# A change to a kernel

A Trainium2 kernel in raw Bass. Each change is traced through the code before it is run; then its result is given, and at the end why.

## The inputs

From the reference program:

~~~python
kernel_name = 'mk_vit_tower_postln_d2_tok_img768_r4_66b065'
~~~

The reference program's inputs, by name, type and shape:

~~~text
x: float32 [32, 3, 84, 84]
L0_tok_conv_w: float32 [192, 3, 16, 16]
L0_tok_conv_b: float32 [192]
L0_tok_pos_table: float32 [1024, 192]
L0_attn_Wq: float32 [192, 48]
L0_attn_Wkv: float32 [192, 384]
L0_attn_Wproj: float32 [192, 192]
L0_attn_bproj: float32 [192]
L0_ffn_Wg: float32 [192, 8]
L0_ffn_W1: float32 [8, 192, 768]
L0_ffn_b1: float32 [8, 768]
L0_ffn_W2: float32 [8, 768, 192]
L0_ffn_b2: float32 [8, 192]
L1_attn_Wq: float32 [192, 384]
L1_attn_Wk: float32 [192, 384]
L1_attn_Wv: float32 [192, 192]
L1_attn_lambda_p: float32 [12, 1, 1]
L1_attn_Wo: float32 [192, 192]
L1_attn_bo: float32 [192]
L1_ffn_Wg: float32 [8, 192]
L1_ffn_bg: float32 [8]
L1_ffn_Wqkv: float32 [576, 192]
L1_ffn_bqkv: float32 [576]
L1_ffn_Wproj: float32 [192, 192]
L1_ffn_bproj: float32 [192]
L1_ffn_A: float32 [8, 16, 192]
L1_ffn_ba: float32 [8, 16]
L1_ffn_Bm: float32 [8, 576, 16]
L1_ffn_bb: float32 [8, 576]
~~~

## The kernel

This version passes the check below. Parts that the changes do not touch are left out, as marked.

~~~python
from contextlib import ExitStack
import concourse.bass as bass
# ... lines 3 to 8 stand in the diff
AX = mybir.AxisListType
B, CIN, IMG, PATCH = 32, 3, 84, 16
SIDE = 32
NB = IMG // PATCH
N = NB * NB
T = B * N
C = 192
CA, CB = 128, C - 128
KP = CIN * PATCH * PATCH
KCH = KP // 128
TT = (T + 127) // 128
TP = TT * 128
PAIRS = (TT + 1) // 2
IG = 4
G = B // IG
GT = IG * N
HALF = T // 2
EPS = 1e-5
E, HID = 8, 768
HC = HID // 128
TOPK = 2
PICKS = TOPK * TT
NBLK = (TOPK * T - E) // 128 + E
NDYN = NBLK - E
THR = (T - 1) // 128
WBUF, XBUF, YBUF = 4, 4, 3
# ... lines 35 to 39 left out
KV = 2 * 128 + C
H1, D1 = 12, 16
HQ = 4
# ... lines 43 to 50 stand in the diff
       ("wqkv", 3 * C), ("wg2", E), ("wbm", 3 * C), ("wp2", C)]
W1B = [("wq1", 2 * C), ("wk1", 2 * C), ("wv1", C), ("wo1", C), ("wg2", E), ("wa2", 128), ("wqkv", 3 * C), ("wp2", C)]
def rows(t):
    return min(128, T - 128 * t)
def view(ap, dims):
    return bass.AP(tensor=ap.tensor, offset=ap.offset, ap=[list(ap.ap[0])] + [list(d) for d in dims])
def build(nc, io):
    with ExitStack() as ctx:
        def sb(name, shape, dt=F32, scope=ctx):
            return scope.enter_context(nc.sbuf_tensor(name, shape, dt))
        def sem(name):
            return ctx.enter_context(nc.semaphore(name))
        ps = ctx.enter_context(nc.psum_tensor("ps", [128, 8, 512], F32))
        consts = sb("consts", [128, sum(w for _, w in CONSTS)])
        w0a, w0b = (sb(n, [r, sum(w for _, w in cols)]) for n, r, cols in (("w0a", 128, W0A), ("w0b", CB + 1, W0B)))
        w1a, w1b = (sb(n, [r, sum(w for _, w in cols)]) for n, r, cols in (("w1a", 128, W1A), ("w1b", 104, W1B)))
        def col(pack, cols, name, r0=0, r1=None):
            at = 0
            for n, width in cols:
                if n == name:
                    return pack[r0:r1 if r1 else pack.shape[0], at:at + width]
                at += width
            raise KeyError(name)
        ident = col(consts, CONSTS, "ident")
        head_mask1 = col(consts, CONSTS, "mask1")
# ... lines 76 to 89 stand in the diff
        wo1a, wo1b = col(w1a, W1A, "wo1"), col(w1b, W1B, "wo1", 0, CB + 1)
        lam_raw = col(w1a, W1A, "lam")
        wg2b = col(w1b, W1B, "wg2", 0, CB + 1)
# ... lines 93 to 101 left out
        x_tok = sb("x_tok", [128, TT, C])
        h_tok = sb("h_tok", [128, TT, C])
# ... lines 104 to 107 left out
        xa = sb("xa", [CA, TP])
        xb = sb("xb", [CB + 1, TP])
        xpa = sb("xpa", [CA, 32 * B])
        xpb = sb("xpb", [104, 32 * B])
        gate_w = sb("gate_w", [128, 8, G, E])
# ... lines 113 to 131 left out
        with ExitStack() as moe:
            sb("below_wqk", [128, 2624], scope=moe)
            wqk_hi = sb("wqk_hi", [128, 4 * C], F32R, scope=moe)
            wqk_lo = sb("wqk_lo", [128, 4 * C], F32R, scope=moe)
            wqk_tail = sb("wqk_tail", [128, 4 * C], F32R, scope=moe)
# ... lines 137 to 145 left out
        ffn = ExitStack()
        w1t = sb("w1t", [128, WBUF, WCOLS], scope=ffn)
        w1u = sb("w1u", [TAILR, WBUF, HID], scope=ffn)
        with ExitStack() as first:
            pat = sb("pat", [128, KCH, T + C], scope=first)
# ... lines 151 to 174 stand in the diff
        hid = sb("hid", [128, 2, HID], scope=ffn)
        ys = sb("ys", [128, YBUF, C], scope=ffn)
        y2 = sb("y2", [128, TT, TOPK, C], scope=ffn)
# ... lines 178 to 186 left out
        wlate_in = sem("wlate_in")
        moec_in = sem("moec_in")
# ... lines 189 to 191 left out
        scattered = [sem(f"scattered{b}") for b in range(YBUF)]
        y2_in = [sem(f"y2_in{p}") for p in range(PAIRS)]
# ... lines 194 to 198 left out
        xT_ready = sem("xT_ready")
        xa_done, xb_done = sem("xa_done"), sem("xb_done")
# ... lines 201 to 209 left out
        summed = sem("summed")
        veps_ready, rstd_ready = sem("veps_ready"), sem("rstd_ready")
        x_ready = sem("x_ready")
        dve_chain = sem("dve_chain")
        x_cast, x_split, x_twice = sem("x_cast"), sem("x_split"), sem("x_twice")
        logits_ready, logits_read = sem("logits_ready"), sem("logits_read")
        shift_ready, gexp_ready, gates_ready = sem("shift_ready"), sem("gexp_ready"), sem("gates_ready")
        gT_ready, gT_done = sem("gT_ready"), sem("gT_done")
        gT_dve = sem("gT_dve")
# ... lines 219 to 225 stand in the diff
        y2_half = sem("y2_half")
        wqk_cast, wqk_split = sem("wqk_cast"), sem("wqk_split")
# ... lines 228 to 232 left out
        o1_ready, o1_done = sem("o1_ready"), sem("o1_done")
        ce_ready, ha_ready, ha_done, hw_done = sem("ce_ready"), sem("ha_ready"), sem("ha_done"), sem("hw_done")
# ... lines 235 to 240 stand in the diff
            whole = 512 // N
            cut = 512 - whole * N
            if j == 0:
                return [(view(dst[:, 0:1], [[32, whole], [1, N]]), view(src[:, 0:1], [[N, whole], [1, N]])),
                        (dst[:, 32 * whole:32 * whole + cut], src[:, whole * N:512])]
            rest = N - cut
            return [(dst[:, 32 * whole + cut:32 * whole + N], src[:, 0:rest]),
                    (view(dst[:, 32 * (whole + 1):32 * (whole + 1) + 1], [[32, B - whole - 1], [1, N]]),
                     view(src[:, rest:rest + 1], [[N, B - whole - 1], [1, N]]))]
# ... lines 250 to 258 left out
        XT_BANK, Y_BANK = [4, 5], [6, 7]
# ... lines 260 to 287 left out
        def _(sp):
            def load(dst, src, s):
                sp.dma_start(dst, src).then_inc(s, 16)
                return 16
# ... lines 292 to 308 left out
            for p in range(PAIRS):
                t0, t1 = 2 * p, min(2 * p + 2, TT)
                sp.wait_ge(x_ready, t1)
# ... lines 312 to 316 left out
            for j in range(E, NBLK):
                e = sp.value_load(blk_expert[0:1, j - E:j - E + 1], min_val=0, max_val=E - 1)
                load_block(j, e)
# ... lines 320 to 329 stand in the diff
            sp.wait_ge(out_sent, 16 * TT)
        @block.gpsimd
        def _(pool):
# ... lines 333 to 348 left out
            def rsqrt(layer):
                for pair in range(PAIRS):
                    ts = slice(2 * pair, min(2 * pair + 2, TT))
                    pool.wait_ge(veps_ready, PAIRS * layer + pair + 1)
                    pool.tensor_tensor(rstd[:, ts], veps[:, ts], neg_half[:, ts], ALU.pow).then_inc(rstd_ready, 1)
                    pool.wait_ge(rstd_ready, PAIRS * layer + pair + 1)
# ... lines 355 to 357 left out
            fill(v_bd[:, :, :, :], 0.0, vbd_zero)
            fill(p1[:, :, :, :, N:32], 0.0, vbd_zero)
# ... lines 360 to 370 stand in the diff
                    pool.wait_ge(xs_turned, j - XBUF + 1)
                pool.indirect_dma_start(xs[:, b, :], None, io["x_rows"], bass.IndirectOffsetOnAxis(from_row[:, j:j + 1], 0)).then_inc(gathered[b], 16)
            def scatter(j):
                b = j % YBUF
                pool.wait_ge(ys_done, j + 1)
                pool.indirect_dma_start(io["y_rows"], bass.IndirectOffsetOnAxis(to_row[:, j:j + 1], 0), ys[:, b, :], None).then_inc(scattered[b], 16)
            pool.wait_ge(rows_out, 16 * PAIRS)
            pool.wait_ge(from_ready, 1)
            for j in range(XBUF):
                gather(j)
            pool.wait_ge(to_ready, 1)
            for j in range(NBLK):
# ... lines 383 to 392 stand in the diff
            rsqrt(3)
        PREP = 11
# ... lines 395 to 398 left out
        def _(pe):
            def keep_busy(bank, n, width=128):
# ... lines 401 to 407 stand in the diff
                    if layer and t % 2 == 0:
                        keep_busy(spare[t // 2], 2)
                    if layer:
                        pe.wait_ge(x_ready, (layer - 1) * TT + t + 1)
                    else:
                        pe.wait_ge([x0_dve, x0_act][(t // 2) % 2], t // 4 + 1)
                    pe.transpose(ps[:, first + t // 4, at:at + n], x_tok[0:n, t, 0:CA], ident[0:n, 0:n])
                    pe.transpose(ps[0:CB, first + 2 + t // 4, at:at + n], x_tok[0:n, t, CA:C], ident[0:n, 0:n]).then_inc(xT_ready, 1)
# ... lines 416 to 425 left out
            for t in range(TT):
                pe.matmul(tok_bank(0, t), sel[:, 128 * t:128 * t + rows(t)], posb,
                          start=False, stop=True, skip_group_check=True).then_inc(conv_done, 1)
# ... lines 429 to 484 left out
            for t in range(TT):
# ... lines 486 to 490 left out
                    pe.wait_ge(o0_dve, 2)
                n = rows(t)
# ... lines 493 to 508 stand in the diff
                    pe.matmul(out, w_hi, x_hi[:, tok], start=True, stop=False)
                    pe.matmul(out, w_hi, x_lo[:, tok], start=False, stop=False)
                    pe.matmul(out, w_lo, x_hi[:, tok], start=False, stop=False)
                    pe.matmul(out, w_tail, xt_hi[:, tok], start=False, stop=False)
# ... lines 513 to 545 stand in the diff
                bank = XT_BANK[j % 2]
                pe.transpose(ps[:, bank, 0:128], xs[:, j % XBUF, 0:CA], ident)
                pe.transpose(ps[0:CB, bank, 128:256], xs[:, j % XBUF, CA:C], ident).then_inc(xs_turned, 1)
# ... lines 549 to 560 left out
            def block_out(j):
# ... lines 562 to 569 stand in the diff
                    mm = pe.matmul(ps[:, Y_BANK[use % 2], 0:C], hid[:, j % 2, 128 * k:128 * k + 128], w1t[:, b, HID + C * k:HID + C * k + C],
                                   start=(k == 0), stop=(k == HC - 1))
                mm.then_inc(y_ready, 1)
            def bias_out(p, use):
                pe.wait_ge(*Y_ENDS[use - 2])
# ... lines 575 to 581 left out
            for j in range(NBLK):
                if j + 2 < NBLK:
                    turn_rows(j + 2)
                if j + 1 < NBLK:
                    block_in(j + 1)
# ... lines 587 to 592 stand in the diff
                        mm = pe.matmul(ps[:, 4 + g // 2, 256 * (g % 2):256 * (g % 2) + C], padded(x, g), w,
                                       start=(start and n == 0 and g % 2 == 0), stop=(stop and n == len(terms) - 1), skip_group_check=True)
# ... lines 595 to 601 left out
            def attention(call, slots, wa, wb):
# ... lines 603 to 634 left out
                def project(t):
                    pe.wait_ge(o1_done, G * call + last_group(t) + 1)
                    if t >= 4 and t % 2 == 0:
                        pe.wait_ge(summed, PAIRS * (2 + call) + t // 2 - 1)
                    cols = slice(128 * t, 128 * t + rows(t))
                    out = ps[0:rows(t), PROJ_BANKS[t // 2], (t % 2) * C:(t % 2) * C + C]
                    pe.matmul(out, oa[:, cols], wa, start=True, stop=False)
                    pe.matmul(out, ob[:, cols], wb, start=False, stop=True).then_inc(proj_ready, 1)
# ... lines 643 to 656 left out
                for t in range(TT):
                    if last_group(t) + 4 > G + 2:
# ... lines 659 to 666 stand in the diff
            values(range(G), [(xpa, wv1a), (xpb[0:CB], wv1b)], True, True).then_inc(v_ready, 1)
            pe.wait_ge(wqk_split, 2)
            pe.wait_ge(x_split, 2)
            pe.wait_ge(x_twice, 1)
            for n_job, (kind, stack) in enumerate(QK_ORDER):
                at = (2 * C if kind == "k" else 0) + 128 * stack
                cols = slice(at, at + 128)
                if n_job >= 2:
                    pe.wait_ge(qk_act, n_job - 1)
                    pe.wait_ge(qk_dve, n_job - 1)
# ... lines 677 to 684 stand in the diff
            for g in range(G):
                pe.matmul(at_group(g, 0, C + E), padded(xpa, g), wvg2a, start=(g % 2 == 0), stop=False, skip_group_check=True)
                mm = pe.matmul(at_group(g, C, C + E), padded(xpb[0:CB + 1], g), wg2b, start=False, stop=True, skip_group_check=True)
            mm.then_inc(logits_ready, 1)
# ... lines 689 to 692 left out
            def first_term(n_job):
                c0, m = jobs[n_job]
                query_or_key(n_job, m, [(wqkva[:, c0:c0 + m], xpa)], True, False)
            def second_term(n_job):
                c0, m = jobs[n_job]
                query_or_key(n_job, m, [(wqkvb[:, c0:c0 + m], xpb)], False, False)
            def last_term(n_job):
                c0, m = jobs[n_job]
                query_or_key(n_job, m, [(wbm[:, c0:c0 + m], hwT)], False, True).then_inc(qk_ready, 1)
# ... lines 702 to 726 left out
        def _(act):
            def copy(out, in_):
# ... lines 729 to 739 stand in the diff
            act.wait_ge(conv_done, 4)
            copy(x_tok[:, 2:4, :], ps[:, 1, 0:2 * C]).then_inc(x0_act, 1)
            act.wait_ge(conv_done, 7)
            copy(x_tok[0:rows(6), 6, :], ps[0:rows(6), 3, 0:C]).then_inc(x0_act, 1)
            act.wait_ge(pool_set, PREP)
            channels_out(0, 4)
            for g in range(0, G, 2):
                act.wait_ge(kv_ready, g + 1)
                copy(k0[:, g, :], ps[:, g % 4, 0:256])
                for i in range(IG):
                    quad = slice(32 * i, 32 * i + 32)
                    ins = copy(v0[quad, g, i, :], ps[quad, g % 4, 256:KV])
                ins.then_inc(kv_act, 1)
            act.wait_ge(q0_ready, 2)
            for quad in (0, 2):
                ins = copy(*queries_out(quad))
            ins.then_inc(q0_act, 1)
            def a0T_out(r):
                act.wait_ge(a0T_ready, r + 1)
                copy(a0T[:, 4 * r:4 * r + 4, :], ps[:, 4 + r % 2, :]).then_inc(a0T_done, 1)
            for r in range(4):
                act.wait_ge(s0_ready, r + 1)
                for h in (2, 3):
                    ins = copy(*heads_out(h, r))
                ins.then_inc(s0_act, 1)
# ... lines 765 to 768 left out
            for half in range(2):
                act.wait_ge(o0_ready, half + 1)
                for out, in_ in reorder(2, half) + reorder(3, half):
                    ins = copy(out, in_)
                ins.then_inc(o0_act, 1)
# ... lines 774 to 780 stand in the diff
            gate_exp(0, TT)
            act.wait_ge(wlate_in, 32)
            copy(wqk_hi[:, :], wqk1a).then_inc(wqk_cast, 1)
            copy(wqk_tail[0:CB, :], wqk1b).then_inc(wqk_cast, 1)
            act.wait_ge(gT_ready, 1)
            copy(gatesT[:, 0:512], ps[0:E, 0, 0:512])
            copy(gatesT[:, 512:T], ps[0:E, 1, 0:T - 512]).then_inc(gT_done, 1)
            for j in range(NBLK):
# ... lines 789 to 791 left out
                z = view(ps[:, z_bank(j), 0:1], [[1, HID]])
                act.activation(hid[:, j % 2, :], z, ACT.Relu).then_inc(hid_done, 1)
# ... lines 794 to 800 stand in the diff
                    act.wait_ge(v_ready, call + 1)
# ... lines 802 to 807 left out
                for n_job, (kind, stack, m) in enumerate(kinds):
# ... lines 809 to 814 left out
                    if kind == "q":
                        copy(qT[0:m, stack, HALF:T], src).then_inc(qk_act, 1)
# ... lines 817 to 840 left out
            for n in range(2):
                act.wait_ge(ha_ready, n + 1)
                copy(adapted(n), ps[:, 2 + n, 0:HALF].rearrange("p (b n) -> p b n", n=N)).then_inc(ha_done, 1)
            act.wait_ge(gT_ready, 2)
            copy(xpb[96:104, 0:512], ps[0:E, 2, :]).then_inc(gT_done, 1)
            attention(1, [("q", 0, 128), ("k", 0, 128), ("kq", 1, 64)], 12)
        @block.vector
        def _(dve):
            links = [0]
            def link(ins):
                links[0] += 1
                ins.then_inc(dve_chain, 1)
                dve.wait_ge(dve_chain, links[0])
            def over(ap, n):
                return bass.AP(tensor=ap.tensor, offset=ap.offset, ap=[list(d) for d in ap.ap] + [[0, n]])
            dve.wait_ge(conv_done, 2)
            dve.tensor_copy(x_tok[:, 0:2, :], ps[:, 0, 0:2 * C]).then_inc(x0_dve, 1)
            dve.wait_ge(conv_done, 6)
# ... lines 859 to 865 stand in the diff
                        ins = dve.tensor_copy(out, in_)
                    ins.then_inc(xb_done, 1)
            dve.wait_ge(pool_set, PREP)
            channels_out(0, 4)
            for g in range(1, G, 2):
                dve.wait_ge(kv_ready, g + 1)
                dve.tensor_copy(k0[:, g, :], ps[:, g % 4, 0:256])
                for i in range(IG):
                    quad = slice(32 * i, 32 * i + 32)
                    ins = dve.tensor_copy(v0[quad, g, i, :], ps[quad, g % 4, 256:KV])
                ins.then_inc(kv_dve, 1)
            dve.wait_ge(q0_ready, 2)
            for quad in (1, 3):
                ins = dve.tensor_copy(*queries_out(quad))
            ins.then_inc(q0_dve, 1)
            def shift0(r):
                dve.wait_ge(s0_ready, r + 1)
                for h in (0, 1):
                    ins = dve.tensor_copy(*heads_out(h, r))
                ins.then_inc(s0_dve, 1)
# ... lines 886 to 904 left out
            def split_w1(e):
                dve.wait_ge(w1_cast, 2 * (e + 1))
                j = e % 2
                dve.tensor_tensor(w1_lo[:, j, :], w1_raw[:, 0, :], w1_hi[:, j, :].bitcast(F32), ALU.subtract).then_inc(w1_split, 1)
                low = w1_tail[CB:128, j, :]
                dve.tensor_tensor(low, w1_raw[CB:128, 1, :], low.bitcast(F32), ALU.subtract).then_inc(w1_split, 1)
            def split_w2(e):
                dve.wait_ge(w2_cast, 2 * (e + 1))
                j = e % 2
                dve.tensor_tensor(w2_lo[:, j], w2_raw[:, :, 0:CA], w2_hi[:, j].bitcast(F32), ALU.subtract).then_inc(w2_split, 1)
                dve.tensor_tensor(w2_tail[:, j, :, CB:2 * CB], w2_raw[:, :, CA:C], w2_tail[:, j, :, 0:CB].bitcast(F32), ALU.subtract).then_inc(w2_split, 1)
            for half in range(2):
                dve.wait_ge(o0_ready, half + 1)
                for out, in_ in reorder(0, half) + reorder(1, half):
                    ins = dve.tensor_copy(out, in_)
                ins.then_inc(o0_dve, 1)
            def stats_of(layer, pair, first, res):
# ... lines 922 to 931 stand in the diff
                                      res[0:n, t0:t1, :], ALU.add).then_inc(summed, 1)
                dve.wait_ge(summed, PAIRS * layer + pair + 1)
                for t in range(t0, t1):
                    ins = dve.bn_stats(stats[0:n, t, :], h_tok[0:n, t, :])
                link(ins)
                for t in range(t0, t1):
                    ins = dve.bn_aggr(mv[0:n, t, :], stats[0:n, t, :])
                link(ins)
                dve.tensor_scalar(veps[:, t0:t1], mv[:, t0:t1, 1], EPS, None, ALU.add).then_inc(veps_ready, 1)
            def normalized(layer, pair):
                dve.wait_ge(rstd_ready, PAIRS * layer + pair + 1)
                for t in range(2 * pair, min(2 * pair + 2, TT)):
                    n = rows(t)
                    dve.tensor_scalar(x_tok[0:n, t, :], h_tok[0:n, t, :], mv[0:n, t, 0:1], rstd[0:n, t:t + 1],
                                      ALU.subtract, ALU.mult).then_inc(x_ready, 1)
            def layernorm(layer, banks, res):
                for pair in range(PAIRS):
                    stats_of(layer, pair, banks[pair], res)
                    if pair >= 1:
# ... lines 951 to 960 stand in the diff
                S = lambda k: gate_s[:, k, 0:tiles]
                grid = view(iota8[:, 0:1], [[0, tiles], [1, E]])
                dve.wait_ge(logits_ready, n + 1)
                dve.tensor_copy(W(0), src).then_inc(logits_read, 1)
                dve.wait_ge(logits_read, n + 1)
                link(dve.tensor_reduce(S(0), W(0), AX.X, ALU.max))
                dve.tensor_tensor(W(1), W(0), over(S(0), E), ALU.subtract).then_inc(shift_ready, 1)
                for pick in range(2):
                    src, top, hot = W(0) if pick == 0 else W(5), S(pick), W(3 + pick)
                    if pick:
                        link(dve.scalar_tensor_tensor(W(5), W(3), -3.0e38, W(0), ALU.mult, ALU.add))
                        link(dve.tensor_reduce(S(1), W(5), AX.X, ALU.max))
                    link(dve.tensor_tensor(W(6), src, over(top, E), ALU.is_equal))
                    link(dve.tensor_tensor(W(7), W(6), grid, ALU.mult))
# ... lines 975 to 995 stand in the diff
            link(dve.tensor_tensor(places[:, 1], rank, places[:, 0], ALU.add))
            link(dve.tensor_tensor(picked[:, :, :, :], hot, view(places[:, 1, 0, 0:1], [[0, TOPK], [1, TT * E]]).rearrange("p k (t e) -> p k t e", e=E), ALU.mult))
            link(dve.tensor_reduce(pick_at[:, 0, :].rearrange("p (k t) -> p k t", k=TOPK), picked[:, :, :, :], AX.X, ALU.add))
# ... lines 999 to 1023 stand in the diff
                wait(dve, z_ready, j - 1)
# ... lines 1025 to 1029 left out
            for j in range(NBLK):
                if j + 2 < NBLK:
                    turned(j + 2)
                use = y_uses(j)
# ... lines 1034 to 1040 stand in the diff
                    n = rows(t0)
                    dve.wait_ge(y_ready, use + 2)
                    dve.tensor_tensor(x_tok[0:n, t0:t1, :], ps[0:n, Y_BANK[(use + 1) % 2], 0:(t1 - t0) * C].rearrange("p (t c) -> p t c", c=C),
# ... lines 1044 to 1050 stand in the diff
            dve.tensor_tensor(dense(x_lo[:, :]), unpadded(xpa), dense(x_hi[:, :].bitcast(F32)), ALU.subtract).then_inc(x_split, 1)
            dve.wait_ge(lam_ready, 1)
# ... lines 1053 to 1055 left out
            def attention(call, kinds, two_sets):
                def values_out():
                    dve.wait_ge(v_ready, call + 1)
                    for i in (0, 1):
                        for h in range(HQ):
                            src = view(ps[32 * i:32 * i + 32, 4, 16 * h:16 * h + 1], [[256, G], [64, 3], [1, 16]])
                            dst = view(v_bd[32 * h:32 * h + 32, i, 0, 16 * h:16 * h + 1], [[IG * C, G], [64, 3], [1, 16]])
                            ins = dve.tensor_copy(dst, src)
                    ins.then_inc(v_dve, 1)
# ... lines 1065 to 1134 left out
def kernel(**inputs):
# ... lines 1136 to 1142 left out
    row = np.arange(128)
    at = np.arange(NB) * SIDE // NB
# ... lines 1145 to 1186 left out
    everywhere = lambda v: [(0, np.broadcast_to(np.asarray(v, np.float32).reshape(1, -1), (128, np.size(v))))]
    e_of, blk = np.arange(E), np.arange(NBLK)
    first_id = np.concatenate([T * k + 128 * np.arange(TT) for k in range(TOPK)])
# ... lines 1190 to 1198 stand in the diff
    wt = np.concatenate([w1[:, :CA], w2.reshape(E, HC, 128, C).transpose(0, 2, 1, 3).reshape(E, 128, HC * C)], axis=2)
    wu = np.concatenate([w1[:, CA:], a["L0_ffn_b1"][:, None], np.zeros((E, TAILR - CB - 1, HID), np.float32)], axis=1)
    sel = np.concatenate([np.arange(N)[:, None] == tok[None, :] % N, np.ones((1, T), bool)]).astype(np.float32)
# ... lines 1202 to 1211 left out
    io, feed = {}, {}
    for name, v in arrays.items():
        feed[f"in_{name}"] = np.ascontiguousarray(v)
        io[name] = nc.dram_tensor(f"in_{name}", v.shape, F32, kind="ExternalInput").ap()
    io["x_rows"] = nc.dram_tensor("x_rows", (T, C), F32).ap()
    io["y_rows"] = nc.dram_tensor("y_rows", (TOPK * T + 128 * NBLK, C), F32).ap()
    io["out"] = nc.dram_tensor("out", (T, C), F32, kind="ExternalOutput").ap()
# ... lines 1219 to 1221 left out
~~~

## The check

Each version is built for the chip and then run in the instruction-level simulator with its race detector on. The run must end, and the outputs must be finite and agree with the reference within bounds. A version can fail by a data race, a semaphore race, a deadlock, NaN or inf, wrong values, a read of memory that it has not written, or a refusal by the build. The simulator fills memory that was never written with NaN and refuses most reads of bytes that still belong to an earlier tile.

## Change 1, to the kernel above

~~~diff
--- before.py
+++ after.py
@@ -3,6 +3,7 @@
 from concourse import mybir
 F32 = mybir.dt.float32
 F32R = mybir.dt.float32r
+BF16 = mybir.dt.bfloat16
 I32 = mybir.dt.int32
 ALU = mybir.AluOpType
 ACT = mybir.ActivationFunctionType
@@ -43,8 +44,9 @@
 R = 16
 ADAPT = 2.0
 CONSTS = [("ident", 128), ("mask1", HQ), ("expert_rows", 128), ("iota8", E)]
-MOEC = [("tri", 128), ("every", 128), ("iota128", 128), ("thr", THR), ("before", (E + 1) * E * THR), ("over", E),
-        ("iota_blk", NBLK), ("ids", 2 * PICKS), ("spare_row", NBLK)]
+MOEC = [("tri", 128), ("every", 128), ("iota128", 128), ("ids", 3 * PICKS), ("thr", THR), ("before", (E + 1) * E), ("over", E),
+        ("iota_blk", NBLK), ("spare_row", NBLK)]
+EXACT = 3 * 128 + 3 * PICKS
 W0A = [("wkv0", KV), ("wq0", 128), ("wp0", 2 * C), ("wg0", E)]
 W0B = [("wkv0", KV), ("wq0", 128), ("bp0", C), ("wg0", E), ("b2", C)]
 W1A = [("wq1", 2 * C), ("wk1", 2 * C), ("wv1", C), ("wo1", C), ("lam", H1), ("wa2", 128),
@@ -76,14 +78,15 @@
         expert_rows = col(consts, CONSTS, "expert_rows", 96, 104)
         iota8 = col(consts, CONSTS, "iota8")
         moec = sb("moec", [128, sum(w for _, w in MOEC)])
-        tri, every, iota128 = (col(moec, MOEC, n) for n in ("tri", "every", "iota128"))
+        moec_h = sb("moec_h", [128, EXACT], BF16)
+        tri, every, iota128, ids = (col(moec_h, MOEC[:4], n) for n in ("tri", "every", "iota128", "ids"))
         thresholds, before, over_base = (col(moec, MOEC, n) for n in ("thr", "before", "over"))
-        iota_blk, ids, spare_row = (col(moec, MOEC, n) for n in ("iota_blk", "ids", "spare_row"))
+        iota_blk, spare_row = (col(moec, MOEC, n) for n in ("iota_blk", "spare_row"))
         wkv0a, wkv0b = col(w0a, W0A, "wkv0"), col(w0b, W0B, "wkv0", 0, CB)
         wq0a, wq0b = col(w0a, W0A, "wq0"), col(w0b, W0B, "wq0", 0, CB)
         wp0 = col(w0a, W0A, "wp0").rearrange("p (s c) -> p s c", s=2)
         bp0 = col(w0b, W0B, "bp0", CB, CB + 1)
-        wg0a, wg0b = col(w0a, W0A, "wg0"), col(w0b, W0B, "wg0", 0, CB)
+        wg0a, wg0b = col(w0a, W0A, "wg0"), col(w0b, W0B, "wg0")
         b2r = col(w0b, W0B, "b2", 0, E)
         wqk1a, wqk1b = w1a[:, 0:4 * C], w1b[0:CB, 0:4 * C]
         wv1a, wv1b = col(w1a, W1A, "wv1"), col(w1b, W1B, "wv1", 0, CB)
@@ -151,24 +154,27 @@
             pos_sel = sb("pos_sel", [N + 1, C + T], scope=first)
             posb, sel = pos_sel[:, 0:C], pos_sel[:, C:]
         over_cmp = sb("over_cmp", [128, E * THR], scope=ffn)
-        over_part = sb("over_part", [128, E + 1, E * THR], scope=ffn)
+        over_count = sb("over_count", [128, E], scope=ffn)
+        over_part = sb("over_part", [128, E + 1, E], scope=ffn)
         over_at = sb("over_at", [128, E + 1], scope=ffn)
         over_to = sb("over_to", [128, E], scope=ffn)
         places = sb("places", [128, 2, TT, E], scope=ffn)
         picked = sb("picked", [128, TOPK, TT, E], scope=ffn)
         pick_at = sb("pick_at", [128, 2, PICKS], scope=ffn)
-        slots = sb("slots", [128, 3, PICKS], I32, scope=ffn)
-        in_row = sb("in_row", [128, PICKS, 128], F32R, scope=ffn)
-        in_blk = sb("in_blk", [128, PICKS, NBLK], scope=ffn)
-        blk_ids = sb("blk_ids", [128, PICKS, NBLK, 2], F32R, scope=ffn)
-        blk_gate = sb("blk_gate", [128, PICKS, NBLK], scope=ffn)
+        pick_mask = sb("pick_mask", [128, TT, E], BF16, scope=ffn)
+        slots = sb("slots", [128, 2, PICKS], I32, scope=ffn)
+        slot_row = sb("slot_row", [128, PICKS], BF16, scope=ffn)
+        in_row = sb("in_row", [128, PICKS, 128], BF16, scope=ffn)
+        in_blk = sb("in_blk", [128, PICKS, NBLK], BF16, scope=ffn)
+        blk_ids = sb("blk_ids", [128, PICKS, NBLK, 3], BF16, scope=ffn)
+        found = sb("found", [128, NBLK, 3], scope=ffn)
+        from_at = sb("from_at", [128, NBLK], scope=ffn)
         blk_cmp = sb("blk_cmp", [128, NDYN, E], scope=ffn)
         blk_sum = sb("blk_sum", [128, NDYN], scope=ffn)
         blk_expert = sb("blk_expert", [128, NDYN], I32, scope=ffn)
         unused = sb("unused", [128, NBLK], scope=ffn)
         from_row = sb("from_row", [128, NBLK], I32, scope=ffn)
         to_row = sb("to_row", [128, NBLK], I32, scope=ffn)
-        slot_gate = sb("slot_gate", [128, NBLK], scope=ffn)
         xs = sb("xs", [128, XBUF, C], scope=ffn)
         xga = sb("xga", [CA, 2, 128], scope=ffn)
         xgb = sb("xgb", [CB + 1, 2, 128], scope=ffn)
@@ -219,7 +225,7 @@
         picks_ready, ranks_ready = sem("picks_ready"), sem("ranks_ready")
         onehot_ready, ids_ready = sem("onehot_ready"), sem("ids_ready")
         from_ready, to_ready, expert_ready = sem("from_ready"), sem("to_ready"), sem("expert_ready")
-        blk_gate_ready, slot_gate_ready, slot_gate_done = sem("blk_gate_ready"), sem("slot_gate_ready"), sem("slot_gate_done")
+        moec_cast, x_turned, xab_done = sem("moec_cast"), sem("x_turned"), sem("xab_done")
         xs_turned, xg_done = sem("xs_turned"), sem("xg_done")
         z_ready, hid_done = sem("z_ready"), sem("hid_done")
         y_ready, ys_done, b2_done = sem("y_ready"), sem("ys_done"), sem("b2_done")
@@ -235,6 +241,8 @@
         def wait(eng, s, value):
             if not isinstance(value, int) or value > 0:
                 eng.wait_ge(s, value)
+        X_BANK = [6, 7, 0, 1]
+        TURN = {0: 0, 2: 1, 3: 2}
         def tok_bank(first, t):
             return ps[0:rows(t), first + t // 2, (t % 2) * C:(t % 2) * C + C]
         def spread(dst, src, j):
@@ -320,10 +328,11 @@
             for b in range(YBUF):
                 sp.wait_ge(scattered[b], 16 * len(range(b, NBLK, YBUF)))
             for p in range(PAIRS):
-                for t in range(2 * p, min(2 * p + 2, TT)):
-                    for k in range(TOPK):
-                        r0 = T * k + 128 * t
-                        load(y2[0:rows(t), t, k, :], io["y_rows"][r0:r0 + rows(t), :], y2_in[p])
+                t0, t1 = 2 * p, min(2 * p + 2, TT)
+                n = rows(t0)
+                for k in range(TOPK):
+                    r0 = T * k + 128 * t0
+                    load(y2[0:n, t0:t1, k, :], io["y_rows"][r0:r0 + n * (t1 - t0), :].rearrange("(t p) c -> p t c", p=n), y2_in[p])
             for t in range(TT):
                 sp.wait_ge(x_ready, 3 * TT + t + 1)
                 load(io["out"][128 * t:128 * t + rows(t), :], x_tok[0:rows(t), t, :], out_sent)
@@ -360,11 +369,12 @@
             fill(ob[CB:CB + 1, :], 1.0, vbd_zero)
             fill(hwT[:, :], 0.0, vbd_zero)
             fill(lam[:, :, :, :], 1.0, vbd_zero)
-            pool.wait_ge(wqk_cast, 2)
-            pool.tensor_tensor(wqk_lo[:, :], wqk1a, wqk_hi[:, :].bitcast(F32), ALU.subtract).then_inc(wqk_split, 1)
-            pool.wait_ge(wqk_split, 1)
-            pool.tensor_tensor(wqk_tail[CB:128, :], wqk1b, wqk_tail[0:CB, :].bitcast(F32), ALU.subtract).then_inc(wqk_split, 1)
-            pool.wait_ge(wqk_split, 2)
+            def split_wqk():
+                pool.wait_ge(wqk_cast, 2)
+                pool.tensor_tensor(wqk_lo[:, :], wqk1a, wqk_hi[:, :].bitcast(F32), ALU.subtract).then_inc(wqk_split, 1)
+                pool.wait_ge(wqk_split, 1)
+                pool.tensor_tensor(wqk_tail[CB:128, :], wqk1b, wqk_tail[0:CB, :].bitcast(F32), ALU.subtract).then_inc(wqk_split, 1)
+                pool.wait_ge(wqk_split, 2)
             def gather(j):
                 b = j % XBUF
                 if j >= XBUF:
@@ -383,10 +393,12 @@
                 if j + XBUF < NBLK:
                     gather(j + XBUF)
                 scatter(j)
+                if j == 3:
+                    split_wqk()
             pool.wait_ge(y_ready, y_uses(NBLK - 1) + 1)
             fill(qT[:, :, T:T + 8], 0.0, vbd_zero)
             rsqrt(1)
-            pool.wait_ge(xb_done, 6)
+            pool.wait_ge(xb_done, 4)
             pool.tensor_copy(dense(xt_hi[CB:128, :]), unpadded(xpb[0:CB, :])).then_inc(x_twice, 1)
             pool.wait_ge(x_twice, 1)
             rsqrt(2)
@@ -401,7 +413,7 @@
                 for _ in range(n):
                     pe.matmul(ps[:, bank, 0:width], ident, w1a[:, 0:width] if width > 128 else ident, start=True, stop=True)
             def to_channels(layer, first):
-                spare = {0: None, 1: [7] * 4, 2: [3, 3, 3, 0], 3: [4] * 4}[layer]
+                spare = {0: None, 2: [3, 3, 3, 0], 3: [4] * 4}[layer]
                 for t in range(TT):
                     n = rows(t)
                     at = 128 * (t % 4)
@@ -493,16 +505,29 @@
                 for s in range(2):
                     pe.matmul(tok_bank(2, t), view(o0[:, 256 * t + s:256 * t + s + 1], [[2, n]]), wp0[:, s, :], start=(s == 0), stop=False)
                 pe.matmul(tok_bank(2, t), xb[CB:CB + 1, 0:n], bp0, start=False, stop=True).then_inc(proj_ready, 1)
-            to_channels(1, 0)
-            pe.wait_ge(summed, 4)
-            for t in range(TT):
-                if t in (0, 4):
-                    pe.wait_ge(xa_done, 3 if t == 0 else 4)
-                    pe.wait_ge(xb_done, 3 if t == 0 else 4)
-                cols = slice(128 * t, 128 * t + 128)
-                pe.matmul(ps[:, 4, E * t:E * t + E], xa[:, cols], wg0a, start=True, stop=False)
-                mm = pe.matmul(ps[:, 4, E * t:E * t + E], xb[0:CB, cols], wg0b, start=False, stop=True)
-            mm.then_inc(logits_ready, 1)
+            def turn_pair(p):
+                if p == 0:
+                    keep_busy(2, 2)
+                for t in range(2 * p, min(2 * p + 2, TT)):
+                    n, at = rows(t), 128 * (t % 2)
+                    pe.wait_ge(x_ready, t + 1)
+                    pe.transpose(ps[:, X_BANK[p], at:at + n], x_tok[0:n, t, 0:CA], ident[0:n, 0:n])
+                    mm = pe.transpose(ps[:, X_BANK[p], 256 + at:256 + at + n], x_tok[0:n, t, CB:C], ident[0:n, 0:n])
+                mm.then_inc(x_turned, 1)
+                keep_busy(3, 2)
+            def logits(p):
+                pe.wait_ge(xab_done, p + 1)
+                for t in range(2 * p, min(2 * p + 2, TT)):
+                    cols = slice(128 * t, 128 * t + 128)
+                    pe.matmul(ps[:, 2, E * t:E * t + E], xa[:, cols], wg0a, start=True, stop=False)
+                    mm = pe.matmul(ps[:, 2, E * t:E * t + E], xb[:, cols], wg0b, start=False, stop=True)
+                return mm
+            pe.wait_ge(summed, 2)
+            for p in range(PAIRS):
+                turn_pair(p)
+                if p >= 1:
+                    logits(p - 1)
+            logits(PAIRS - 1).then_inc(logits_ready, 1)
             def split_product(banks, w_hi, w_lo, w_tail):
                 halves = [(ps[:, banks + n, 0:HALF], slice(n * HALF, (n + 1) * HALF)) for n in range(2)]
                 for out, tok in halves:
@@ -513,33 +538,30 @@
                 for out, tok in halves:
                     mm = pe.matmul(out, w_tail[0:CB], xt_lo[:, tok], start=False, stop=True)
                 return mm
-            pe.wait_ge(moec_in, 16)
+            pe.wait_ge(wlate_in, 32)
+            keep_busy(3, 3, 384)
+            pe.wait_ge(moec_cast, 1)
             pe.wait_ge(picks_ready, 1)
-            M = lambda t, n: gate_w[0:n, 6, t, :]
-            pe.matmul(ps[:, 5, 0:E * (TT - 1)], tri, gate_w[:, 6, 0:TT - 1, :], start=True, stop=False, skip_group_check=True)
+            for t in range(TT - 1):
+                pe.matmul(ps[:, 5, E * (t + 1):E * (TT + 1)].rearrange("p (t e) -> p t e", e=E), every, view(pick_mask[:, t, :], [[0, TT - t], [1, E]]),
+                          start=(t == 0), stop=False, skip_group_check=True)
+            pe.matmul(ps[:, 5, 0:E * (TT - 1)], tri, pick_mask[:, 0:TT - 1, :], start=False, stop=False, skip_group_check=True)
             n = rows(TT - 1)
-            pe.matmul(ps[:, 5, E * (TT - 1):E * TT], tri[0:n, :], M(TT - 1, n), start=False, stop=False, skip_group_check=True)
-            for t in range(TT):
-                n = rows(t)
-                left = TT - t
-                mm = pe.matmul(ps[:, 5, E * (t + 1):E * (TT + 1)].rearrange("p (t e) -> p t e", e=E), every[0:n, :], view(M(t, n), [[0, left], [1, E]]),
-                               start=False, stop=(t == TT - 1), skip_group_check=True)
-            mm.then_inc(ranks_ready, 1)
+            pe.matmul(ps[:, 5, E * (TT - 1):E * TT], tri[0:n, :], pick_mask[0:n, TT - 1, :], start=False, stop=False, skip_group_check=True)
+            pe.matmul(ps[:, 5, E * TT:E * (TT + 1)], every[0:n, :], pick_mask[0:n, TT - 1, :], start=False, stop=True, skip_group_check=True).then_inc(ranks_ready, 1)
             pe.wait_ge(gates_ready, 1)
             for t in range(TT):
                 n = rows(t)
                 mm = pe.transpose(ps[0:E, t // 4, 128 * (t % 4):128 * (t % 4) + n], gates[0:n, t, :], ident[0:n, 0:n])
             mm.then_inc(gT_ready, 1)
-            pe.wait_ge(onehot_ready, 1)
+            keep_busy(3, 5, 384)
             for i in range(PICKS):
+                if i % TT == 0:
+                    pe.wait_ge(onehot_ready, i // TT + 1)
                 n = rows(i % TT)
-                mm = pe.matmul(ps[:, 6, 0:2 * NBLK], in_row[0:n, i, :], blk_ids[0:n, i, :, :].rearrange("p b v -> p (b v)"), start=(i == 0), stop=(i == PICKS - 1))
+                mm = pe.matmul(ps[:, 6, 0:3 * NBLK], in_row[0:n, i, :], blk_ids[0:n, i, :, :].rearrange("p b v -> p (b v)"), start=(i == 0), stop=(i == PICKS - 1))
             mm.then_inc(ids_ready, 1)
-            pe.wait_ge(blk_gate_ready, 1)
-            for i in range(PICKS):
-                n = rows(i % TT)
-                mm = pe.matmul(ps[:, 7, 0:NBLK], in_row[0:n, i, :].bitcast(F32), blk_gate[0:n, i, :], start=(i == 0), stop=(i == PICKS - 1))
-            mm.then_inc(slot_gate_ready, 1)
+            keep_busy(3, 4, 384)
             def turn_rows(j):
                 pe.wait_ge(gathered[j % XBUF], 16 * (j // XBUF + 1))
                 wait(pe, xg_done, 2 * (j - 1))
@@ -562,8 +584,7 @@
                 b, use = j % WBUF, y_uses(j)
                 pe.wait_ge(hid_done, j + 1)
                 if j == 0:
-                    pe.wait_ge(to_ready, 1)
-                    pe.wait_ge(slot_gate_done, 1)
+                    pe.wait_ge(from_ready, 1)
                 if use >= 2:
                     pe.wait_ge(*Y_ENDS[use - 2])
                 for k in range(HC):
@@ -587,6 +608,7 @@
                 block_out(j)
                 if j in B2_AFTER:
                     bias_out(B2_AFTER[j], y_uses(j) + 1)
+            keep_busy(2, 10, 384)
             def values(gs, terms, start, stop):
                 for g in gs:
                     for n, (x, w) in enumerate(terms):
@@ -659,8 +681,8 @@
                         project(t)
             QK_JOBS = [6, 9]
             to_channels(2, 4)
-            pe.wait_ge(xa_done, 6)
-            pe.wait_ge(xb_done, 6)
+            pe.wait_ge(xa_done, 4)
+            pe.wait_ge(xb_done, 4)
             pe.wait_ge(summed, 8)
             pe.wait_ge(wlate_in, 32)
             pe.wait_ge(vbd_zero, 7)
@@ -677,8 +699,8 @@
                 split_product(2 * (n_job % 2), wqk_hi[:, cols], wqk_lo[:, cols], wqk_tail[:, cols]).then_inc(qk_ready, 1)
             attention(0, [(0, 0, 0, 0), (1, 0, 64, 0), (0, 1, 0, 1), (1, 1, 64, 1), (0, 2, 0, 2), (1, 2, 64, 2)], wo1a, wo1b)
             to_channels(3, 0)
-            pe.wait_ge(xa_done, 8)
-            pe.wait_ge(xb_done, 8)
+            pe.wait_ge(xa_done, 6)
+            pe.wait_ge(xb_done, 6)
             pe.wait_ge(summed, 12)
             def at_group(g, c0, c1):
                 return ps[:, 4 + g // 2, 256 * (g % 2) + c0:256 * (g % 2) + c1]
@@ -729,11 +751,8 @@
                 return act.activation(out, in_, ACT.Copy)
             def channels_out(layer, first):
                 for j in range(2):
-                    act.wait_ge(xT_ready, layer * TT + (4 if j == 0 else TT))
-                    n = 512 if j == 0 else T - 512
-                    outs = spread(xpa, ps[:, first + j, :], j) if layer != 1 else []
-                    if layer == 1:
-                        outs.append((xa[:, 512 * j:512 * j + n], ps[:, first + j, 0:n]))
+                    act.wait_ge(xT_ready, TURN[layer] * TT + (4 if j == 0 else TT))
+                    outs = spread(xpa, ps[:, first + j, :], j)
                     for out, in_ in outs:
                         ins = copy(out, in_)
                     ins.then_inc(xa_done, 1)
@@ -774,7 +793,13 @@
                 if half == 0:
                     a0T_out(2)
                     a0T_out(3)
-            channels_out(1, 0)
+            act.wait_ge(moec_in, 16)
+            copy(moec_h[:, :], moec[:, 0:EXACT]).then_inc(moec_cast, 1)
+            for p in range(PAIRS):
+                c0, n = 256 * p, min(256, T - 256 * p)
+                act.wait_ge(x_turned, p + 1)
+                copy(xa[:, c0:c0 + n], ps[:, X_BANK[p], 0:n])
+                copy(xb[0:CB, c0:c0 + n], ps[CB:128, X_BANK[p], 256:256 + n]).then_inc(xab_done, 1)
             def gate_exp(n, tiles):
                 act.wait_ge(shift_ready, n + 1)
                 act.activation(gate_w[:, 2, 0:tiles], gate_w[:, 1, 0:tiles], ACT.Exp).then_inc(gexp_ready, 1)
@@ -794,7 +819,7 @@
             act.wait_ge(wlate_in, 32)
             act.activation(lam_exp[:, :], lam_raw[:, :], ACT.Exp).then_inc(lam_ready, 1)
             channels_out(2, 4)
-            act.wait_ge(xa_done, 6)
+            act.wait_ge(xa_done, 4)
             copy(dense(x_hi[:, :]), unpadded(xpa)).then_inc(x_cast, 1)
             def attention(call, kinds, exps):
                 def values_out():
@@ -859,7 +884,7 @@
             dve.tensor_copy(x_tok[:, 4:6, :], ps[:, 2, 0:2 * C]).then_inc(x0_dve, 1)
             def channels_out(layer, first):
                 for j in range(2):
-                    dve.wait_ge(xT_ready, layer * TT + (4 if j == 0 else TT))
+                    dve.wait_ge(xT_ready, TURN[layer] * TT + (4 if j == 0 else TT))
                     n = 512 if j == 0 else T - 512
                     outs = spread(xpb[0:CB], ps[0:CB, first + 2 + j, :], j)
                     for out, in_ in outs:
@@ -922,10 +947,14 @@
                 t0, t1 = 2 * pair, min(2 * pair + 2, TT)
                 n = rows(t0)
                 if layer == 1:
-                    dve.wait_ge(y2_in[pair], 32 * (t1 - t0))
-                    dve.tensor_tensor(h_tok[0:n, t0:t1, :], res[0:n, t0:t1, :], y2[0:n, t0:t1, 0, :], ALU.add).then_inc(y2_half, 1)
+                    dve.wait_ge(y2_in[pair], 16 * TOPK)
+                    for t in range(t0, t1):
+                        ins = dve.scalar_tensor_tensor(h_tok[0:n, t, :], y2[0:n, t, 0, :], pick_at[0:n, 1, t:t + 1], res[0:n, t, :], ALU.mult, ALU.add)
+                    ins.then_inc(y2_half, 1)
                     dve.wait_ge(y2_half, pair + 1)
-                    dve.tensor_tensor(h_tok[0:n, t0:t1, :], h_tok[0:n, t0:t1, :], y2[0:n, t0:t1, 1, :], ALU.add).then_inc(summed, 1)
+                    for t in range(t0, t1):
+                        ins = dve.scalar_tensor_tensor(h_tok[0:n, t, :], y2[0:n, t, 1, :], pick_at[0:n, 1, TT + t:TT + t + 1], h_tok[0:n, t, :], ALU.mult, ALU.add)
+                    ins.then_inc(summed, 1)
                 else:
                     dve.wait_ge(proj_ready, (layer - (layer > 1)) * TT + t1)
                     dve.tensor_tensor(h_tok[0:n, t0:t1, :], ps[0:n, first, 0:(t1 - t0) * C].rearrange("p (t c) -> p t c", c=C),
@@ -951,10 +980,6 @@
                         normalized(layer, pair - 1)
                 normalized(layer, PAIRS - 1)
             layernorm(0, [2, 3, 4, 5], x_tok)
-            halves = [slice(0, 512), slice(512, T)]
-            for j, cols in enumerate(halves):
-                dve.wait_ge(xT_ready, TT + (4 if j == 0 else TT))
-                dve.tensor_copy(xb[0:CB, cols], ps[0:CB, 2 + j, 0:cols.stop - cols.start]).then_inc(xb_done, 1)
             def gating(n, factor, src):
                 tiles = src.ap[-2][1] if len(src.ap) == 3 else src.ap[1][1] * src.ap[2][1]
                 W = lambda k: gate_w[:, k, 0:tiles, :]
@@ -975,21 +1000,21 @@
                     link(dve.tensor_reduce(S(2 + pick), W(7), AX.X, ALU.min))
                     link(dve.tensor_tensor(hot, grid, over(S(2 + pick), E), ALU.is_equal))
                 if n == 0:
-                    dve.tensor_tensor(W(6), W(3), W(4), ALU.add).then_inc(picks_ready, 1)
-                else:
-                    link(dve.tensor_tensor(W(6), W(3), W(4), ALU.add))
+                    dve.tensor_tensor(pick_mask[:, :, :], W(3), W(4), ALU.add).then_inc(picks_ready, 1)
+                link(dve.tensor_tensor(W(6), W(3), W(4), ALU.add))
                 dve.wait_ge(gexp_ready, n + 1)
                 link(dve.tensor_reduce(S(4), W(2), AX.X, ALU.add))
                 link(dve.reciprocal(S(5), S(4)))
                 link(dve.tensor_tensor(W(7), W(2), over(S(5), E), ALU.mult))
                 dve.scalar_tensor_tensor(gates[:, 0:tiles, :], W(7), factor, W(6), ALU.mult, ALU.mult).then_inc(gates_ready, 1)
-            gating(0, 1.0, ps[:, 4, 0:TT * E].rearrange("p (t e) -> p t e", e=E))
+            gating(0, 1.0, ps[:, 2, 0:TT * E].rearrange("p (t e) -> p t e", e=E))
             dve.wait_ge(ranks_ready, 1)
             rank = ps[:, 5, 0:TT * E].rearrange("p (t e) -> p t e", e=E)
             totals = ps[:, 5, TT * E:(TT + 1) * E]
             hot = gate_w[:, 3:5, 0:TT, :]
             link(dve.tensor_tensor(over_cmp[:, :].rearrange("p (e m) -> p e m", m=THR), over(totals, THR), view(thresholds, [[0, E], [1, THR]]), ALU.is_gt))
-            link(dve.tensor_tensor(over_part[:, :, :], view(over_cmp[:, :], [[0, E + 1], [1, E * THR]]), before.rearrange("p (i n) -> p i n", i=E + 1), ALU.mult))
+            link(dve.tensor_reduce(over_count[:, :], over_cmp[:, :].rearrange("p (e m) -> p e m", m=THR), AX.X, ALU.add))
+            link(dve.tensor_tensor(over_part[:, :, :], view(over_count[:, :], [[0, E + 1], [1, E]]), before.rearrange("p (i n) -> p i n", i=E + 1), ALU.mult))
             link(dve.tensor_reduce(over_at[:, :], over_part[:, :, :], AX.X, ALU.add))
             link(dve.scalar_tensor_tensor(over_to[:, :], over_at[:, 0:E], 128.0, over_base, ALU.mult, ALU.add))
             link(dve.scalar_tensor_tensor(places[:, 0], rank, 128.0, view(over_to[:, :], [[0, TT], [1, E]]), ALU.is_ge, ALU.mult))
@@ -999,25 +1024,25 @@
             first_e = gate_s[:, 2:4, 0:TT]
             link(dve.scalar_tensor_tensor(slots[:, 0, :].rearrange("p (k t) -> p k t", k=TOPK), first_e, 128.0,
                                           pick_at[:, 0, :].rearrange("p (k t) -> p k t", k=TOPK), ALU.mult, ALU.add))
-            dve.tensor_scalar(slots[:, 1, :], slots[:, 0, :], 127, None, ALU.bitwise_and)
-            link(dve.tensor_scalar(slots[:, 2, :], slots[:, 0, :], 7, None, ALU.arith_shift_right))
-            link(dve.tensor_tensor(in_blk[:, :, :], over(slots[:, 2, :], NBLK), view(iota_blk, [[0, PICKS], [1, NBLK]]), ALU.is_equal))
-            dve.tensor_tensor(blk_ids[:, :, :, :], over(in_blk[:, :, :], 2), view(ids, [[2, PICKS], [0, NBLK], [1, 2]]), ALU.mult)
-            dve.tensor_tensor(in_row[:, :, :], over(slots[:, 1, :], 128), view(iota128, [[0, PICKS], [1, 128]]), ALU.is_equal).then_inc(onehot_ready, 1)
+            link(dve.tensor_scalar(slots[:, 1, :], slots[:, 0, :], 7, None, ALU.arith_shift_right))
+            link(dve.scalar_tensor_tensor(slot_row[:, :], slots[:, 1, :], -128.0, slots[:, 0, :], ALU.mult, ALU.add))
+            link(dve.tensor_tensor(in_blk[:, :, :], over(slots[:, 1, :], NBLK), view(iota_blk, [[0, PICKS], [1, NBLK]]), ALU.is_equal))
+            dve.tensor_tensor(blk_ids[:, :, :, :], over(in_blk[:, :, :], 3), view(ids, [[3, PICKS], [0, NBLK], [1, 3]]), ALU.mult)
+            for k in range(TOPK):
+                part = slice(TT * k, TT * k + TT)
+                dve.tensor_tensor(in_row[:, part, :], over(slot_row[:, part], 128), view(iota128, [[0, TT], [1, 128]]), ALU.is_equal).then_inc(onehot_ready, 1)
             link(dve.tensor_tensor(picked[:, :, :, :], hot, view(gates[:, 0, 0:1], [[0, TOPK], [1, TT * E]]).rearrange("p k (t e) -> p k t e", e=E), ALU.mult))
-            link(dve.tensor_reduce(pick_at[:, 1, :].rearrange("p (k t) -> p k t", k=TOPK), picked[:, :, :, :], AX.X, ALU.add))
-            dve.tensor_tensor(blk_gate[:, :, :], in_blk[:, :, :], over(pick_at[:, 1, :], NBLK), ALU.mult).then_inc(blk_gate_ready, 1)
+            dve.tensor_reduce(pick_at[:, 1, :].rearrange("p (k t) -> p k t", k=TOPK), picked[:, :, :, :], AX.X, ALU.add)
             dve.wait_ge(ids_ready, 1)
-            found = ps[:, 6, 0:2 * NBLK].rearrange("p (b v) -> p b v", v=2)
-            dve.tensor_copy(from_row[:, :], found[:, :, 0]).then_inc(from_ready, 1)
-            link(dve.scalar_tensor_tensor(unused[:, :], found[:, :, 1], 0.0, spare_row, ALU.is_equal, ALU.mult))
-            dve.scalar_tensor_tensor(to_row[:, :], unused[:, :], -1.0, found[:, :, 1], ALU.add, ALU.add).then_inc(to_ready, 1)
+            link(dve.tensor_copy(found[:, :, :], ps[:, 6, 0:3 * NBLK].rearrange("p (b v) -> p b v", v=3)))
+            link(dve.scalar_tensor_tensor(from_at[:, :], found[:, :, 0], -1.0, found[:, :, 1], ALU.add, ALU.add))
+            dve.tensor_scalar(from_row[:, :], from_at[:, :], 0.0, None, ALU.max).then_inc(from_ready, 1)
+            link(dve.scalar_tensor_tensor(unused[:, :], found[:, :, 0], 0.0, spare_row, ALU.is_equal, ALU.mult))
+            link(dve.tensor_tensor(unused[:, :], unused[:, :], found[:, :, 0], ALU.add))
+            dve.scalar_tensor_tensor(to_row[:, :], unused[:, :], -1.0, found[:, :, 2], ALU.add, ALU.add).then_inc(to_ready, 1)
             link(dve.tensor_tensor(blk_cmp[:, :, :], view(over_at[:, 1:E + 1], [[0, NDYN], [1, E]]), over(iota_blk[:, E:NBLK], E), ALU.is_le))
             link(dve.tensor_reduce(blk_sum[:, :], blk_cmp[:, :, :], AX.X, ALU.add))
             dve.tensor_scalar(blk_expert[:, :], blk_sum[:, :], float(E - 1), None, ALU.min).then_inc(expert_ready, 1)
-            dve.wait_ge(slot_gate_ready, 1)
-            dve.tensor_copy(slot_gate[:, :], ps[:, 7, 0:NBLK]).then_inc(slot_gate_done, 1)
-            dve.wait_ge(slot_gate_done, 1)
             dve.wait_ge(vbd_zero, 1)
             def turned(j):
                 dve.wait_ge(xs_turned, j + 1)
@@ -1034,7 +1059,7 @@
                 dve.wait_ge(y_ready, use + 1)
                 if j >= YBUF:
                     dve.wait_ge(scattered[j % YBUF], 16 * (j // YBUF))
-                dve.tensor_scalar(ys[:, j % YBUF, :], ps[:, Y_BANK[use % 2], 0:C], slot_gate[:, j:j + 1], None, ALU.mult).then_inc(ys_done, 1)
+                dve.tensor_copy(ys[:, j % YBUF, :], ps[:, Y_BANK[use % 2], 0:C]).then_inc(ys_done, 1)
                 if j in B2_AFTER:
                     p = B2_AFTER[j]
                     t0, t1 = 2 * p, min(2 * p + 2, TT)
@@ -1044,7 +1069,7 @@
                                       x_tok[0:n, t0:t1, :], ALU.add).then_inc(b2_done, 1)
             layernorm(1, [0, 1, 2, 3], x_tok)
             channels_out(2, 4)
-            dve.wait_ge(xb_done, 6)
+            dve.wait_ge(xb_done, 4)
             link(dve.tensor_copy(dense(xt_hi[0:CB, :]), unpadded(xpb[0:CB, :])))
             dve.tensor_tensor(dense(xt_lo[:, :]), unpadded(xpb[0:CB, :]), dense(xt_hi[0:CB, :].bitcast(F32)), ALU.subtract).then_inc(x_split, 1)
             dve.wait_ge(x_cast, 1)
@@ -1190,9 +1215,10 @@
     moec = {
         "tri": [(0, row[:, None] < row[None, :])], "every": [(0, np.ones((128, 128)))],
         "iota128": everywhere(row), "thr": everywhere(128 * np.arange(1, THR + 1)),
-        "before": everywhere(np.broadcast_to(e_of[None, :, None] < np.arange(E + 1)[:, None, None], (E + 1, E, THR))),
+        "before": everywhere(e_of[None, :] < np.arange(E + 1)[:, None]),
         "over": everywhere(128 * (E - 1 - e_of)), "iota_blk": everywhere(blk - E),
-        "ids": [(0, np.stack([row[:, None] + first_id % T, row[:, None] + first_id + 1], axis=-1).reshape(128, -1))],
+        "ids": [(0, np.stack([np.broadcast_to(row[:, None] + 1, (128, PICKS)), np.broadcast_to(first_id % T, (128, PICKS)),
+                              np.broadcast_to(first_id, (128, PICKS))], axis=-1).reshape(128, -1))],
         "spare_row": [(0, TOPK * T + 1 + 128 * blk[None, :] + row[:, None])],
     }
     w1, w2 = a["L0_ffn_W1"], a["L0_ffn_W2"]
~~~

### Trace

**Step 1. Hunks in order.**
- Constants: BF16, MOEC reordered (`ids` 42 wide, `before` 72), EXACT = 384 + 42 = 426.
- Views: `moec_h` in bf16 holds `tri, every, iota128, ids`. `wg0b` grows from 64 to 65 rows.
- Buffers: `over_count`, `pick_mask`, `slot_row`, `found`, `from_at` are new. `in_row`, `in_blk`, `blk_ids` become bf16. `blk_gate`, `slot_gate` go.
- Semaphores: `moec_cast`, `x_turned`, `xab_done` replace three. X_BANK and TURN are new.
- SP: one y2 load per pair and pick.
- Pool: the wqk split moves to after scatter 3. The `xb_done` wait becomes 4.
- PE: `turn_pair`/`logits` replace `to_channels(1, 0)`. Rank matmuls are reordered, gate matmuls removed, keep_busy added on banks 2 and 3.
- ACT: casts moec and copies xa and xb.
- DVE: layer 1 sum with gates, gating, slot arithmetic, `found`, plain copy into `ys`.
- Host: `before` and `ids`.

**Step 2. Sizes and bf16 exactness.** T = 800, TT = 7, the last tile has 32 rows, PAIRS = 4, PICKS = 14, NBLK = 20. Is every cast value exact with 8 significand bits? `row + 1` reaches 128. `first_id % T` is 128t, at most 768 = 3·256. For k = 1 `first_id` is 800 + 128t: 25·32, 29·32, up to 49·32 = 1568, all of at most six bits. `iota128` and `slot_row` stay under 128, and the masks are 0 or 1. `col(moec_h, MOEC[:4], n)` spans 426 columns, which is EXACT. Nothing is rounded, and the matmuls accumulate into fp32 PSUM with both operands bf16.

**Step 3. Who fills moec_h.** ACT does `act.wait_ge(moec_in, 16)`, copies, and increments `moec_cast`. PE waits `moec_cast` 1 before ranks. DVE reads `thresholds`, `iota128` and `ids` only after `ranks_ready`, which follows it. The moec load is in left-out lines; nothing printed before it needs ACT's later steps. The bytes are written before their first read.

**Step 4. PSUM for the turns.** Pair 0 goes to bank 6, pair 1 to 7, pair 2 to 0, pair 3 to 1. Does DVE still read a bank that PE writes? `layernorm(0, [2, 3, 4, 5], x_tok)` reads 2 to 5. PE holds `pe.wait_ge(summed, 2)`, so banks 2 and 3 have been read before keep_busy on 2 and 3. Banks 4 and 5 are untouched here. ACT reads bank 6 after `x_turned` 1 while PE writes 3 and 7. Offsets within a bank end at 256 + 128 + 128 = 512. Earlier users of bank 6 are in left-out attention lines; the o0 waits precede the projections, which precede `x_ready`.

**Step 5. Channel order.** Transposing `x_tok[0:n, t, CB:C]` puts channels 64 to 191 on partitions 0 to 127. ACT takes `ps[CB:128, ...]`, channels 128 to 191, into `xb[0:CB]`. Pair 3 has n = min(256, 32) = 32. `xab_done` sits on the second copy; ScalarE's queue is strict FIFO and the xa copy precedes it. `logits(p)` waits p + 1. The channels match.

**Step 6. The 65th row of logits.** `xb[:, cols]` now includes row CB. Row CB is read earlier as a bias row in `xb[CB:CB+1, 0:n]`, so it exists for columns 0 to 127. Its fill beyond that, and row CB of `wg0` in the host pack, are in left-out lines. This cannot be closed from print, though nothing printed shows a fault.

**Step 7. Rank matmuls.** t = 0, start=True, writes columns 8 to 63 and clears the bank's bits. t = 1 to 5 add to 8(t+1) to 63. `tri` then writes columns 0 to 47 with start False: columns 0 to 7 have clear bits, so they are overwritten, and the rest accumulate. The last tile adds 48 to 55 and 56 to 63 with K = 32. The PSUM page of the Trainium skill states that a matmul without `first_mm` overwrites where the bit is clear and adds where it is set, so every sum is right. Bank 5 was read by `stats_of` pair 3 before `picks_ready`.

**Step 8. Counts after removing layer 1.** `xT_ready` gets 7 each from layers 0, 2 and 3; TURN gives bases 0, 7, 14. `xa_done` and `xb_done` reach 2, 4, 6. The waits in PE, ACT, DVE and Pool read 4 and 6. `spare` loses key 1, and that call is gone. The counts agree.

**Step 9. DVE slot arithmetic.** `over_count` sums six comparisons per expert, then the product with `before[9, 8]` gives the old total. `slot_row` is slot − 128·(slot >> 7), 0 to 127 for negative slots as well. `blk_ids` has no increment; does PE see it? `in_row` for k = 0 follows on the same DVE queue and carries `onehot_ready`, as its completion comes after. PE waits 1 at i = 0 and 2 at i = 7; the halves are disjoint.

**Step 10. Rows.** A used slot gives f = (row+1, 128t, first_id): from_row = row + 128t, to_row = row + first_id. An unused slot gives −1, raised to 0 by `ALU.max`, and to_row = 1600 + 128·blk + row, at most 4159 of 4160. Each dependent step is linked.

**Step 11. Bank 6 and the removed gate waits.** `block_out(0)` writes bank 6 after `from_ready`; the only read of bank 6 is the linked copy to `found`, which precedes it. Removing `slot_gate_done` leaves no reader of bank 7. keep_busy on 3 comes after logits, in PE order. keep_busy(2, 10, 384) follows the last block's `hid_done` wait of 20, so ACT has read every z bank.

**Step 12. Gate applied late.** `y = ys` is unscaled; layer 1 adds `y2 * pick_at` for each pick. `pick_at[:, 1]` has no link of its own, but linked DVE operations after it finish first. Could a later tile overlay `pick_at`? Pool's `fill(qT[:, :, T:T + 8], ...)` runs after the last y_ready, before layer 1; where `qT` lies is left out. `y2`, also in ffn, already had to survive there. The y2 loads are two per pair, 32 = 16·TOPK; pair 3 uses p = 32 and one tile.

**Step 13. Deadlock and weights.** PE waits `wlate_in` 32 before reading `w1a[:, 0:384]` in keep_busy. Pool's gathers formerly waited on wqk_cast, itself after `wlate_in`, so the load cannot hang on the gathers. `split_wqk` at j = 3 needs only ACT's casts, made before its block loop; PE waits `wqk_split` 2 later. Space shrinks overall, `in_row` alone by 3584 bytes.

**Step 14. Weighing.** No fault is established. The riskiest new access is DVE's late read of `pick_at`, followed by row CB of `xb`; the first is ordered by the later linked operations and the second rests partly on unprinted fills. In PSUM, `pe.wait_ge(summed, 2)` and `from_ready` close the new bank uses. The forecast is a pass.

Verdict before the run: it passes the check (chance of passing: 80 in 100).

### Result

The version passed the check. It also gave the right result on a Trainium2 chip.

## Why change 1 passed

A near version failed with a data race:

~~~text
RaceCondition: Single-core race (core 0)
READ(w1a) without proper synchronization with prior op WRITE(w1a) that updates wlate_in to 16, but this READ only waited on wlate_in >= 0. The prior op is SDMA packets on HWDGE queue of SP (qSPDynamicHW) engines 0,1,2,3,4,5,6,7,8,9,10,11,12,13,14,15 (#19 on engine 0).
Prior Instruction I-71 :  SP DMACopy out=[dt.float32@w1a_set:[[2644, 128], [1, 2644]]] in=[dt.float32@in_w1a_set:[[2644, 128], [1, 2644]]] queue=qSPDynamicHW mode=Copy oob_is_err=True cce_op=AluOpType.bypass single_packet=False ant_dge_precooked=True  update:S[wlate_in]+=16
[cut]
~~~

From that version to this one:

~~~diff
--- before.py
+++ after.py
@@ -539,4 +539,5 @@
                     mm = pe.matmul(out, w_tail[0:CB], xt_lo[:, tok], start=False, stop=True)
                 return mm
+            pe.wait_ge(wlate_in, 32)
             keep_busy(3, 3, 384)
             pe.wait_ge(moec_cast, 1)
~~~

The place where the near version broke is PE's new filler before the rank matmuls. `keep_busy(3, 3, 384)` has `width > 128`, so `keep_busy` streams `w1a[:, 0:width]` instead of `ident`. `w1a` comes by a DMA on SP's queue, counted on `wlate_in`.

This version puts `pe.wait_ge(wlate_in, 32)` directly before the call. The near version differs only in lacking that line. Its message names `READ(w1a)` against the load that updates `wlate_in` to 16, and says the read had waited only for `wlate_in >= 0`.

Neither wait printed next would have helped. Both stand after the filler, and they concern other data: `moec_cast` follows ACT's cast of `moec`, `picks_ready` follows DVE's gating. ACT's own `act.wait_ge(wlate_in, 32)` comes later in ACT's program.

The three later 384-wide calls that the change adds sit behind the same wait in PE's program. The calls in `turn_pair` use the default width, hence only `ident`. That bank 3 receives a meaningless product does not excuse the read.

The deciding rule comes from the message and the DMA page of the Trainium skill: data is known to have landed only once the full semaphore count has arrived. A chip run of the near version is not run.

The trace in hindsight. The forecast was right. Step 13 decided it with "PE waits `wlate_in` 32 before reading `w1a[:, 0:384]`", though only in passing; step 14 ranked `pick_at` and row CB as riskier.

Step 11 is false twice. "the only read of bank 6 is the linked copy to `found`": ACT's copies also read bank 6 for pair 0, ordered by `xab_done`, and the copy into `ys` reads it later. "leaves no reader of bank 7": ACT reads it for pair 1, and the `ys` copy does too; only the removed gate read is gone. "keep_busy on 3 comes after logits" holds, of the calls that the change adds, only for the 384-wide ones: `turn_pair(0)` runs `keep_busy(3, 2)` before any logits, after the wait on `summed`.

Steps 3, 4, 6 and 12 rested partly on left-out lines: the moec load, earlier bank 6 users, row CB of `xb` and `wg0`, the place of `qT`. The passing check and the correct chip run settle these doubts for the version run.

To carry over. When filler matmuls are added to keep PE busy, check which operand each width selects and that PE has waited for the full count of the DMA that loads it, itself or through a signal that another engine sends after its own wait for that count, even though the product is thrown away.
